# A change to a kernel

A Trainium2 kernel in raw Bass. Each change is traced through the code before it is run; then its result is given, and at the end why.

## The inputs

From the reference program:

~~~python
kernel_name = 'mk_flamingo_gated_d2_seqx_r2_d0c4ad'
~~~

The reference program's inputs, by name, type and shape:

~~~text
x: float32 [4, 1024, 1024]
ctx_2048: float32 [4, 1024, 1024]
g_xattn: float32 [2]
g_ffn: float32 [2]
L0_ffn_weight: float32 [1024, 1024]
L0_ffn_norm_weight: float32 [1024]
L1_ffn_router_w: float32 [1024, 8]
L1_ffn_Wa: float32 [8, 1024, 128]
L1_ffn_Wb: float32 [8, 128, 1024]
~~~

## The kernel

This version passes the check below. Parts that the changes do not touch are left out, as marked.

~~~python
from contextlib import ExitStack
import concourse.bass as bass
from concourse import mybir
P = 128
B, S, D = 4, 1024, 1024
TILES = B * S // P
PER_BATCH = S // P
KB = D // P
HALF = 512
E, RANK = 8, 128
HEAD_ROWS = 128
FP8_MAX, ACT_EPS, W_EPS = 448.0, 1e-4, 1e-6
# ... lines 13 to 20 left out
ROUND_FP8 = 1.5 * 2.0 ** 20
STEP_FP8 = 2.0 ** 20
FP8_MIN_NORMAL = 2.0 ** -6
EXP_MASK = 0x7F80
SPLIT7 = 2.0 ** 17 + 1.0
TINY = 1e-17
F32, F16, BF16 = mybir.dt.float32, mybir.dt.float16, mybir.dt.bfloat16
U32, U16 = mybir.dt.uint32, mybir.dt.uint16
ALU = mybir.AluOpType
ACT = mybir.ActivationFunctionType
AX = mybir.AxisListType
ds = bass.ds
FIRST, LAST = -10, TILES + 1
C_ABS, C_ROUND, C_FILL, C_MAX = 10, 9, 8, 19
PREP = 24
X_RING, C_RING = 7, 12
GROUPS, GROUP_ROWS, CHUNK = 16, 64, 8
HALF_CHUNK = CHUNK // 2
TABLE_STEPS = tuple(PER_BATCH * b - C_ABS for b in range(1, B))
C_GROUPS = ((0, 4), (4, 2), (6, 2), (8, 3), (11, 1))
# ... lines 41 to 47 stand in the diff
        self.sem, self.per = sem, per
    def at(self, tile, k=None, shift=0):
        return tile * self.per + (self.per * shift + (self.per if k is None else k))
def flamingo_two_layers(nc, x, ctx_in, g_xattn, g_ffn, w0, gamma, router_w, wa, wb, out):
    x_rows = x.rearrange("b s d -> (b s) d")
    c_rows = ctx_in.rearrange("b s d -> (b s) d")
    c_columns = ctx_in.rearrange("b (s r) (k q) -> b k s r q", s=GROUPS, k=KB)
    c_sets = ctx_in.rearrange("b (s r) (k q) -> b r s k q", s=GROUPS, k=KB)
    o_rows = out.rearrange("b s d -> (b s) d")
    x1_rows = nc.dram_tensor("x1_scratch", (B * S, D), F32, kind="Internal").ap()
    def rows(t, tile):
        return t[ds(tile * P, P), :]
    with ExitStack() as stack:
        def sb(name, shape, dt=F32):
            return stack.enter_context(nc.sbuf_tensor(name, shape, dt))
        def signal(name, per=1):
            return Signal(stack.enter_context(nc.semaphore(name)), per)
        def signals(name, n, per=1):
            return [signal(f"{name}{i}", per) for i in range(n)]
        tern = sb("tern", [P, KB, D], F16)
        wa_both = sb("wa_both", [P, 2, KB, D], F16)
        wa_hi, wa_lo = wa_both[:, 0], wa_both[:, 1]
        wb_hi, wb_lo = sb("wb_hi", [P, E, D], F16), sb("wb_lo", [P, E, D], F16)
        probs = sb("probs", [P, 2 * KB * D], F16)
        arena = [None, None] + [sb(f"arena{i}", [P, KB * D], F16) for i in range(2, 4)]
        slot = [sb(f"slot{i}", [P, D]) for i in range(14)]
# ... lines 74 to 76 left out
        neg_half, neg_one = sb("neg_half", [P, TILES]), sb("neg_one", [P, 1])
        half_pow = sb("half_pow", [P, 2])
        head_tab = sb("head_tab", [P, TILES, 3])
        row_tab = sb("row_tab", [P, TILES, 2])
        row_ab = sb("row_ab", [P, TILES])
        def lo_hi(t):
            v = t.bitcast(F16) if isinstance(t, bass.AP) else t[:].bitcast(F16)
            return v[:, 0:D], v[:, D:2 * D]
        tiny, used = sb("tiny", [P, 512]), [0]
        def small(n=1):
            used[0] += n
            return tiny[:, used[0] - n:used[0]]
        def quarters(ap):
            return ap.rearrange("p (a n) -> p a n", n=D)
        a2, a3 = quarters(arena[2][:].bitcast(F32)), quarters(arena[3][:].bitcast(F32))
        XP = [a2[:, i] for i in range(4)] + [a3[:, i] for i in range(3)]
        XS = a3[:, 3]
        XSTEP, CSTEP = [[t.bitcast(BF16)[:, i * D:(i + 1) * D] for i in range(2)] for t in (XS, slot[3][:])]
        XC = [slot[i] for i in range(3)]
        GSQ = slot[10]
        XQ = lo_hi(slot[5])
# ... lines 98 to 104 stand in the diff
        wide = slot[13][:, 384:HALF]
        W0T = slot[13][:, HALF:D].bitcast(F16)
# ... lines 107 to 118 stand in the diff
        apart = [small(2 * KB).rearrange("p (k two) -> p k two", two=2)[:, :, 0] for i in range(5)]
        xam, xrec, xsafe, xk = apart[0], apart[1], apart[2], apart[3:5]
        xt2 = small(KB)
        xdh, xdl = (slot[13][:, 192 + i * 32:224 + i * 32].rearrange("p (a k) -> p a k", a=4) for i in range(2))
        BK = PER_BATCH * KB
        own_block, csafe = slot[13][:, HALF:HALF + BK], slot[13][:, HALF + BK:HALF + 2 * BK]
        cjunk = slot[13][:, HALF + 2 * BK:HALF + 3 * BK]
        cam = slot[13][:, HALF + 3 * BK:HALF + 3 * BK + 2 * PER_BATCH].rearrange("p (b i) -> p b i", b=2)
        diag = slot[13][:, D - 2 * P:D].bitcast(F16).rearrange("p (b n) -> p b n", b=2)
        cham, crh, cbm, crb = small(PER_BATCH), small(PER_BATCH), small(), small()
        cmx, cown, crec, crk, cstep = small(), small(), small(), small(2), small(2)
        cdq, ct2, cdh, cdl = small(), small(), small(), small()
        ecol = small(B)
        wst, wfin = small(3 * KB), small(4)
        wsum, wmax = small(), small()
        wsc, winv, wam, winvs, wamp, wab, ocol, rcol = (
            small(), small(), small(3), small(3), small(3), small(),
            small(), small())
        ea, ec, eden, erec = (small(TILES) for i in range(4))
        esum = small(2)
        gmax, gone, groot, gsc, ginv, gq, wgate, c2col = (small() for i in range(8))
        X2, KX, T3, T4 = (slot[0], slot[1], slot[2]), slot[3], slot[5], slot[6]
        Y = T3
        Q2, Q2T = lo_hi(slot[7])
        QHL = (lo_hi(slot[8]), lo_hi(slot[9]))
        K2, V2 = ([arena[2][:, (4 * i + 2 * par) * D:(4 * i + 2 * par + 2) * D] for par in range(2)] for i in range(2))
        P2, T42 = [slot[i][:].bitcast(F16) for i in (12, 13)], slot[10][:].bitcast(F16)
        MT, HT = slot[11][:].bitcast(F16), slot[4][:].bitcast(F16)
# ... lines 147 to 149 left out
        KHL, VHL = [halves(k) for k in K2], [halves(v) for v in V2]
# ... lines 151 to 169 left out
        g_turn, g_spread = accs[0:1, 0, 0:P], accs[:, 1, 0:1]
        def blocks(ap):
            return ap.rearrange("p (k n) -> p k n", k=ap.shape[1] // P)
        def spread(ap, n=P):
            return ap.unsqueeze(2).to_broadcast([P, ap.shape[1], n])
        const_in, ids, gates, rw_in = signal("const_in", 16), signal("ids"), signal("gates"), signal("rw_in", 16)
        gsq, blocked = signal("gsq"), signal("blocked")
        c0_in, c_in = signals("c0_in", len(C_GROUPS), 16 * KB), signals("c_in", C_RING, 16 * CHUNK)
        ca_max, cf_wide, cf_spread = signal("ca_max"), signal("cf_wide", 2), signal("cf_spread")
        cf_d, cf_k, cf_diag, cf_tab = signal("cf_d", 12), signal("cf_k", 2), signal("cf_diag", 2), signal("cf_tab", 4)
        c_a, c_s, c_u, c_q = (signal(f"c_{n}") for n in ("a", "s", "u", "q"))
        c_fill, c_out = signal("c_fill", 2), signal("c_out", 2)
        x_in, x_st, x_rs, x_xc = (signals("x_in", 2, 16), signal("x_st", 4), signal("x_rs"),
                                        signal("x_xc"))
        x_am, x_k, x_v, x_s, x_u, x_q = (signal("x_am", 3), signal("x_k"), signal("x_v"), signal("x_s", 2), signal("x_u"),
                                         signal("x_q"))
        x_d, x_hi, x_lo, x_turned = signal("x_d", 3), signal("x_hi"), signal("x_lo"), signals("x_turned", 2, 32)
        mm1, e_x1, x1_out, e_st, e_sq, e_max = (signal("mm1"), signal("e_x1"), signal("x1_out", 16), signal("e_st"),
                                                signal("e_sq"), signal("e_max"))
        st_in, st_red = signals("st_in", 2, 16), signal("st_red")
# ... lines 190 to 198 stand in the diff
        l3_st, l3_p, l3_t, l3_hi, l3_lo = (signal("l3_st", 3), signal("l3_p", 3), signal("l3_t"), signal("l3_hi"),
                                           signal("l3_lo"))
        kx_in, k_hi, k_lo, k_turned = signal("kx_in", 16), signal("k_hi"), signal("k_lo"), signal("k_turned", 16)
        s_sc, s_mx, s_nb, s_exp, s_ri = (signal("s_sc", 8), signal("s_mx", 8), signal("s_nb", 8),
                                         signal("s_exp", 8), signal("s_ri", 16))
        s_ph, s_pl, s_pv, s_x3 = signal("s_ph", 8), signal("s_pl", 8), signal("s_pv", 2), signal("s_x3", 2)
        s_pt = signal("s_pt0", 16 * KB // 2), signal("s_pt1", 16 * KB // 2)
        l4_st, l4_p, l4_n, l4_t, l4_hi, l4_lo = (signal("l4_st", 3), signal("l4_p", 3), signal("l4_n", 4),
                                                 signal("l4_t"), signal("l4_hi"), signal("l4_lo"))
        m_turned, r_mm, r_d, r_exp, r_comb = (signal("m_turned", 16), signal("r_mm"), signal("r_d", 11),
                                              signal("r_exp"), signal("r_comb", 2))
        h_mm, h_s, h_hi, h_lo, h_turned = (signal("h_mm", 2), signal("h_s", 2), signal("h_hi", 2), signal("h_lo", 2),
                                           signal("h_turned", 16))
        h_part = signals("h_part", 2, 32)
        o_mm, o_x4, o_out = signal("o_mm", 2), signal("o_x4", 2), signal("o_out", 16)
        block = stack.enter_context(nc.Block())
        def weight_tile(kind, r):
            if kind == 0:
                return w0[ds(r * P, P), :]
            if kind == 1:
                return wa[:, ds(r * P, P), :].rearrange("e k r -> k e r")
            return wb[ds(r, 1), :, :].rearrange("e r n -> (e r) n")
        def weight_slot(t, kind):
            return t.rearrange("p (e r) -> p e r", e=E) if kind == 1 else t
        def after(eng, sig, tile, k=None):
            if tile >= 0:
                eng.wait_ge(sig.sem, sig.at(tile, k))
        def is_x(n):
            return 0 <= n < TILES
        def maxima_of(j):
            return [m for m in range(PER_BATCH, TILES) if j == (m - C_MAX + 1 if m < 2 * PER_BATCH else m - C_MAX)]
        def stats_of(j):
            return [t for t in range(2 * KB) if t * STAT_STEPS // (2 * KB) == j]
        def is_c(m, start=0):
            return start <= m < TILES
# ... lines 234 to 237 left out
        def load_c_columns(eng, m, count, k, sig):
            b, i = divmod(m, PER_BATCH)
            at = m % C_RING
            if at == C_RING - 1:
                ring, first = slot[4][:], 0
            else:
                ring, first = (tern, wb_hi, wb_lo)[at // 4][:].rearrange("p e n -> p (e n)").bitcast(F32), at % 4
# ... lines 245 to 257 left out
        def _(sp):
            def load_c(m):
# ... lines 260 to 262 left out
                after(sp, c_q, m + count - 1 - C_RING)
# ... lines 264 to 269 left out
            for n in range(X_EARLY):
                sp.dma_start(XP[n], rows(x_rows, n)).then_inc(x_in[n].sem, 16)
# ... lines 272 to 277 left out
            sp.dma_start(rw_raw, router_w.rearrange("(k p) e -> p k e", p=P)).then_inc(rw_in.sem, 16)
            def load_x(n):
                after(sp, x_xc, n - 2)
                if n >= X_RING:
                    sp.wait_ge(x1_out.sem, x1_out.at(n - X_RING))
                    sp.wait_ge(e_sq.sem, e_sq.at(n - X_RING))
                sp.dma_start(XP[n % X_RING], rows(x_rows, n)).then_inc(x_in[n % 2].sem, 16)
            def load_stat(t):
                kind, r = divmod(t, KB)
                after(sp, st_red, t - 2)
                sp.dma_start(weight_slot(WST[t % 2][:], kind + 1), weight_tile(kind + 1, r)).then_inc(st_in[t % 2].sem, 16)
            def load_sum(t):
                if t == 0:
                    sp.wait_ge(gsq.sem, 1)
                after(sp, s0_red, t - 1)
                if t < KB:
                    sp.dma_start(gamma_b[:], weight_tile(0, t)).then_inc(s0_in.sem, 16)
                else:
                    sp.dma_start(gamma_b[:], gamma.partition_broadcast(P)).then_inc(gamma_in.sem, 16)
            def load_prep(r):
# ... lines 298 to 311 stand in the diff
                after(sp, mm1, n - 2)
                for i in range(2):
                    sp.dma_start_transpose(blocks(XT[n % 2][i]), XHL[n % 2][i]).then_inc(x_turned[n % 2].sem, 16)
            def turn_w0(r):
                sp.wait_ge(w_tern.sem, w_tern.at(r))
                sp.dma_start_transpose(tern[:, :, r * P:(r + 1) * P], W0T).then_inc(w_turned.sem, 16)
            def store_x1(n):
                sp.wait_ge(e_x1.sem, e_x1.at(n))
                sp.dma_start(rows(x1_rows, n), XP[n % X_RING]).then_inc(x1_out.sem, 16)
            load_x(2)
            load_x(3)
            for n in range(X_EARLY):
                turn_x(n)
            for j in range(FIRST, LAST + 1):
                if is_x(j + 5) and j + 5 > 3:
                    load_x(j + 5)
                if is_c(j + C_MAX + 1, C_RING):
                    load_c(j + C_MAX + 1)
                for t in stats_of(j + 1):
                    load_stat(t)
                if is_x(j + 1) and j + 1 >= X_EARLY:
# ... lines 333 to 350 stand in the diff
                after(sp, k_lo, n - 1)
                sp.dma_start(KX[:], rows(c_rows, n)).then_inc(kx_in.sem, 16)
            def load_x1(n):
                if n >= 3:
                    sp.wait_ge(s_x3.sem, s_x3.at(n - 3))
                sp.dma_start(X2[n % 3][:], rows(x1_rows, n)).then_inc(xa_in[n % 3].sem, 16)
            def store_last(h):
                cols = slice(h * HALF, (h + 1) * HALF)
                sp.wait_ge(o_x4.sem, o_x4.at(TILES - 1, h + 1))
                sp.dma_start(rows(o_rows, TILES - 1)[:, cols], X3[(TILES - 1) % 2][:, cols]).then_inc(o_out.sem, 16)
            def turn_hidden_half(n, h):
                sp.wait_ge(h_hi.sem, h_hi.at(n, h + 1))
                sp.wait_ge(h_lo.sem, h_lo.at(n, h + 1))
                after(sp, o_mm, n - 1)
                for part in range(2):
                    first = part * KB + h * KB // 2
                    sp.dma_start_transpose(blocks(HT)[:, first:first + KB // 2], T42[:, first * P:(first + KB // 2) * P])\
                      .then_inc(h_part[h].sem, 16)
            def store_out(n):
                sp.wait_ge(o_x4.sem, o_x4.at(n))
                sp.dma_start(rows(o_rows, n), X3[n % 2]).then_inc(o_out.sem, 16)
# ... lines 372 to 397 left out
            for n in range(-2, TILES + 2):
# ... lines 399 to 415 left out
                if before and n - 2 < TILES - 1:
# ... lines 417 to 426 left out
            for h in range(2):
                turn_hidden_half(TILES - 1, h)
            for h in range(2):
                store_last(h)
            sp.wait_ge(o_out.sem, o_out.at(TILES))
        @block.gpsimd
        def _(pool):
# ... lines 434 to 447 left out
            def x_low(n):
                pool.wait_ge(x_q.sem, x_q.at(n))
# ... lines 450 to 454 left out
            def x_round(n):
# ... lines 456 to 458 left out
                pool.tensor_tensor(XQ[n % 2], XC[n % 3][:], XSTEP[n % 2], ALU.subtract).then_inc(x_q.sem, 1)
            def c_round(m):
                pool.wait_ge(c_u.sem, c_u.at(m))
                after(pool, c_fill, m - 2)
                pool.tensor_tensor(CQ[m % 2], C[m % C_RING], CSTEP[m % 2], ALU.subtract).then_inc(c_q.sem, 1)
# ... lines 464 to 476 left out
            def row_norms(k, first, count):
                cols = slice(first, first + count)
                pool.wait_ge(e_sq.sem, e_sq.at(first + count - 1))
# ... lines 480 to 486 left out
            def weight_factors():
                pool.wait_ge(wf_dve.sem, 10)
                pool.tensor_scalar(wamp[:], winvs[:], AMP, 1.0, ALU.mult, ALU.mult).then_inc(wf_pool.sem, 1)
# ... lines 490 to 501 left out
            for j in range(FIRST, LAST + 1):
# ... lines 503 to 514 left out
                if j == PREP - 1:
                    weight_factors()
                if j == PREP - 4:
                    weight_roots()
                if j == TILES - 1:
                    row_norms(0, 0, TILES - 2)
            row_norms(1, TILES - 2, 2)
# ... lines 522 to 530 left out
            def query_low(n):
                pool.wait_ge(l3_hi.sem, l3_hi.at(n))
                pool.tensor_tensor(QHL[n % 2][1], T3[:], QHL[n % 2][0], ALU.subtract).then_inc(l3_lo.sem, 1)
            def hidden_low(n, h):
                half = slice(h * HALF, (h + 1) * HALF)
                pool.wait_ge(h_hi.sem, h_hi.at(n, h + 1))
                pool.tensor_tensor(T4HL[1][:, half], T4[:, half], T4HL[0][:, half], ALU.subtract).then_inc(h_lo.sem, 1)
# ... lines 538 to 551 left out
            for n in range(-1, TILES + 1):
# ... lines 553 to 580 left out
        def _(act):
            def by_block(dst, src, factors, sig):
                for k in range(KB):
                    a = act.activation(dst[:, k * P:(k + 1) * P], src[:, k * P:(k + 1) * P], ACT.Identity,
                                       scale=factors[:, k:k + 1])
                a.then_inc(sig.sem, 1)
            def centre(n):
# ... lines 588 to 590 left out
                after(act, x_q, n - 3)
                act.activation(XC[n % 3][:], XP[n % X_RING], ACT.Identity, bias=xmv[:, i, 0:1], scale=-1.0)\
# ... lines 593 to 596 left out
            def x_high(n):
                act.wait_ge(x_q.sem, x_q.at(n))
# ... lines 599 to 601 left out
                by_block(XHL[n % 2][0], XQ[n % 2], xdh[:, n % 4], x_hi)
            def c_abs(m):
                b, i = divmod(m, PER_BATCH)
                if i == 0:
                    act.wait_ge(cf_k.sem, cf_k.at(b))
                after(act, c_q, m - 2)
                act.activation(CSTEP[m % 2], C[m % C_RING], ACT.Abs, scale=cstep[:, b % 2:b % 2 + 1]).then_inc(c_a.sem, 1)
            def c_evict(m, half):
                b, i = divmod(m, PER_BATCH)
                act.wait_ge(c_fill.sem, c_fill.at(m, half + 1))
                if i == 0:
                    after(act, mm1, (b - 1) * PER_BATCH - 1)
                r = i * CHUNK + half * HALF_CHUNK
                act.activation(w_out[b % 2][:, :, :, r:r + HALF_CHUNK], filled, ACT.Identity, scale=1.0 / FILL)\
                   .then_inc(c_out.sem, 1)
            def x1_square(n):
                act.wait_ge(e_st.sem, e_st.at(n))
                after(act, e_max, n - 1)
                act.activation(SQ, XP[n % X_RING], ACT.Square, bias=row_tab[:, n, 0:1],
# ... lines 621 to 631 stand in the diff
                   .then_inc(st_red.sem, 1)
            for n in range(X_EARLY):
                centre(n)
            for n in range(X_EARLY):
                x_scale(n)
            for n in range(X_EARLY):
                x_high(n)
            for j in range(FIRST, LAST + 1):
                if j == -5:
                    act.wait_ge(const_in.sem, 48)
                    act.activation(gate[:], gate_in[:], ACT.Tanh).then_inc(gates.sem, 1)
                    act.activation(GSQ[:], gamma_b[:], ACT.Square).then_inc(gsq.sem, 1)
                if j == PREP:
                    act.wait_ge(wf_pool.sem, 5)
                    act.wait_ge(mm1.sem, mm1.at(PREP - 1))
                    act.wait_ge(c_q.sem, c_q.at(TILES - 1))
                if j < 0 and is_c(j + C_ABS):
                    c_abs(j + C_ABS)
                if is_x(j + 1) and j + 1 >= X_EARLY:
                    x_high(j + 1)
                if is_x(j + 2) and j + 2 >= X_EARLY:
                    x_scale(j + 2)
                if is_c(j + C_FILL):
                    c_evict(j + C_FILL, 0)
                if is_x(j + 4) and j + 4 >= X_EARLY:
                    centre(j + 4)
                if is_c(j + C_FILL):
                    c_evict(j + C_FILL, 1)
                for t in stats_of(j):
                    weight_stat(t)
                if j >= 0 and is_c(j + C_ABS):
# ... lines 663 to 668 stand in the diff
            def key_high(n):
                act.wait_ge(kx_in.sem, kx_in.at(n))
                act.activation(KHL[n % 2][0], KX[:], ACT.Identity, scale=head_tab[:, n, 0:1]).then_inc(k_hi.sem, 1)
            def exp(n, c):
                act.wait_ge(s_mx.sem, s_mx.at(n, c + 1))
                act.activation(nbias[c % 2][:], nmx[c % 2][:], ACT.Identity, scale=head_tab[:, n, 1:2]).then_inc(s_nb.sem, 1)
                act.wait_ge(s_nb.sem, s_nb.at(n, c + 1))
                if c >= 2:
                    act.wait_ge(s_pl.sem, s_pl.at(n, c - 1))
                else:
                    after(act, s_pl, n - 1, KB - 1 + c)
                act.activation(PF[c % 2], sc[:, c % 2, :], ACT.Exp, bias=nbias[c % 2][:], scale=head_tab[:, n, 1:2],
                               accum_out=rsum[c % 2][:]).then_inc(s_exp.sem, 1)
            def prob_high(n, c):
                act.wait_ge(s_ri.sem, s_ri.at(n, 2 * c + 2))
                chunks = s_pt[c % 2]
                if n > 0 or c >= 2:
                    act.wait_ge(chunks.sem, chunks.at(n, 16 * (c // 2)))
                act.activation(PH[c % 2], PF[c % 2], ACT.Identity, scale=rinv[c % 2][:]).then_inc(s_ph.sem, 1)
            def query_full(n):
                act.wait_ge(l3_p.sem, l3_p.at(n))
                after(act, s2_y, n)
                act.activation(T3[:], X2[n % 3][:], ACT.Identity, bias=nb3[:], scale=rs3[:]).then_inc(l3_t.sem, 1)
# ... lines 692 to 695 left out
            def rows_full(n):
                act.wait_ge(l4_p.sem, l4_p.at(n))
                act.activation(T4[:], X3[n % 2], ACT.Identity, bias=nb4[:], scale=rs4[:]).then_inc(l4_t.sem, 1)
# ... lines 699 to 710 left out
            for n in range(-1, TILES + 1):
# ... lines 712 to 752 left out
        def _(pe):
# ... lines 754 to 758 left out
            def fill(m, half):
                b, i = divmod(m, PER_BATCH)
                if half == 0:
                    pe.wait_ge(c_q.sem, c_q.at(m))
# ... lines 763 to 767 left out
                    if m - C_FILL == PREP - 2:
                        pe.wait_ge(wf_dve.sem, 6)
                    if m - C_FILL == PREP - 1:
# ... lines 771 to 777 left out
                mm.then_inc(c_fill.sem, 1)
            def product(j, ks):
                w = j // PER_BATCH % 2
                hi, lo = XT[j % 2]
                for k in ks:
                    cols = slice(k * P, (k + 1) * P)
                    for lhs, rhs, start, stop in ((hi, w_hi[w], k == 0, False), (hi, w_lo[w], False, False),
# ... lines 785 to 790 left out
            for j in range(FIRST, TILES):
# ... lines 792 to 805 left out
                if j == PREP - 3:
# ... lines 807 to 810 left out
                if j == PREP - 2:
# ... lines 812 to 869 left out
            def router(n):
                pe.wait_ge(m_turned.sem, m_turned.at(n))
                after(pe, s2_x2, min(n + 2, TILES - 1))
# ... lines 873 to 878 left out
            def hidden(n, h, ks):
# ... lines 880 to 884 left out
                mm = three_pass_half((ACC_H0, ACC_H1)[h], h, MTHL[0], MTHL[1], wa_hi, wa_lo, ks)
                if ks[-1] == KB - 1:
                    mm.then_inc(h_mm.sem, 1)
            def output(n, h, ks):
                if ks[0] == 0:
# ... lines 890 to 892 left out
                    else:
                        after(pe, s2_x2, min(n + 3, TILES - 1))
                mm = three_pass_half((ACC_O0, ACC_O1)[h], h, HTHL[0], HTHL[1], wb_hi, wb_lo, ks)
                if ks[-1] == KB - 1:
                    mm.then_inc(o_mm.sem, 1)
            def output_last(h, ks):
                mm = three_pass_half((ACC_H0, ACC_O1)[h], h, HTHL[0], HTHL[1], wb_hi, wb_lo, ks)
                if ks[-1] == KB - 1:
                    mm.then_inc(o_mm.sem, 1)
            every, early, late = range(KB), range(KB // 2), range(KB // 2, KB)
            for n in range(-1, TILES + 1):
# ... lines 904 to 916 left out
                if before:
                    output(n - 2, 0, late)
# ... lines 919 to 931 left out
                if prev:
                    hidden(n - 1, 1, late)
# ... lines 934 to 937 left out
            pe.wait_ge(h_s.sem, h_s.at(TILES - 1, 1))
            output_last(0, early)
            pe.wait_ge(o_x4.sem, o_x4.at(TILES - 2))
            output_last(1, early)
            pe.wait_ge(h_part[1].sem, h_part[1].at(0))
            output_last(0, late)
            output_last(1, late)
        @block.vector
        def _(dve):
# ... lines 947 to 953 left out
            def x_mask(n):
                dve.wait_ge(x_v.sem, x_v.at(n))
                after(dve, x_q, n - 2)
                dve.tensor_scalar(XSTEP[n % 2].bitcast(U16), XC[n % 3][:].bitcast(U16)[:, 1::2], EXP_MASK, None,
                                  ALU.bitwise_and).then_inc(x_s.sem, 1)
            def x_step(n):
                s = XSTEP[n % 2]
                dve.wait_ge(x_s.sem, x_s.at(n, 1))
                dve.tensor_scalar(s, s, FP8_MIN_NORMAL, ROUND_FP8, ALU.max, ALU.mult).then_inc(x_s.sem, 1)
            def x_add(n):
                v = XC[n % 3][:]
                dve.wait_ge(x_s.sem, x_s.at(n))
                dve.tensor_tensor(v, v, XSTEP[n % 2], ALU.add).then_inc(x_u.sem, 1)
# ... lines 967 to 977 left out
            def x_stats(n):
# ... lines 979 to 981 left out
                row_stats(XP[n % X_RING], xst, xmv[:, i], x_st, n)
# ... lines 983 to 1003 left out
            def x_split(n, part):
                d, hi, lo = xsafe, xdh[:, n % 4], xdl[:, n % 4]
                if part == 0:
                    dve.scalar_tensor_tensor(out=xt2[:], in0=d, scalar=SPLIT7, in1=d, op0=ALU.mult,
                                             op1=ALU.subtract).then_inc(x_d.sem, 1)
                if part == 1:
                    dve.wait_ge(x_d.sem, x_d.at(n, 1))
                    dve.scalar_tensor_tensor(out=hi, in0=d, scalar=SPLIT7, in1=xt2[:], op0=ALU.mult,
                                             op1=ALU.subtract).then_inc(x_d.sem, 1)
                if part == 2:
                    dve.wait_ge(x_d.sem, x_d.at(n, 2))
                    dve.tensor_tensor(lo, d, hi, ALU.subtract).then_inc(x_d.sem, 1)
# ... lines 1016 to 1026 left out
            def c_factors(b):
# ... lines 1028 to 1035 left out
                dve.tensor_tensor_reduce(out=cjunk, in0=csafe, in1=own_block, scale=1.0, scalar=0.0, op0=ALU.mult,
# ... lines 1037 to 1050 left out
                dve.scalar_tensor_tensor(out=ct2[:], in0=cdq[:], scalar=SPLIT7, in1=cdq[:], op0=ALU.mult,
                                         op1=ALU.subtract).then_inc(cf_d.sem, 1)
                dve.wait_ge(cf_d.sem, cf_d.at(b, 10))
                dve.scalar_tensor_tensor(out=cdh[:], in0=cdq[:], scalar=SPLIT7, in1=ct2[:], op0=ALU.mult,
                                         op1=ALU.subtract).then_inc(cf_d.sem, 1)
                dve.wait_ge(cf_d.sem, cf_d.at(b, 11))
                dve.tensor_tensor(cdl[:], cdq[:], cdh[:], ALU.subtract).then_inc(cf_d.sem, 1)
                dve.wait_ge(cf_d.sem, cf_d.at(b, 12))
                turned = ident.rearrange("p (s k) -> p k s", k=KB)
                after(dve, c_fill, (b - 1) * PER_BATCH - 1)
                for part, col in enumerate((cdh, cdl)):
                    dve.tensor_scalar(diag[:, i, part * P:(part + 1) * P].rearrange("p (k s) -> p k s", k=KB), turned,
                                      col[:], FILL, ALU.mult, ALU.mult).then_inc(cf_diag.sem, 1)
                dve.wait_ge(cf_diag.sem, cf_diag.at(b))
            def finish_x1(n):
# ... lines 1066 to 1069 left out
                dve.scalar_tensor_tensor(out=XP[n % X_RING], in0=sc[:, n % 2, :], scalar=ecol[:, b:b + 1], in1=XP[n % X_RING],
# ... lines 1071 to 1073 left out
            def x1_max(n):
                dve.wait_ge(e_sq.sem, e_sq.at(n))
                dve.tensor_tensor_reduce(out=SQ, in0=SQ, in1=GSQ[:], scale=1.0, scalar=0.0, op0=ALU.mult,
# ... lines 1077 to 1096 left out
                dve.wait_ge(wf_dve.sem, 7)
                dve.tensor_scalar(wide[0:1, :], ones[0:1, :], wsum[0:1, :], None, ALU.mult).then_inc(wf_dve.sem, 1)
            def weight_factors():
                dve.wait_ge(wf_pe.sem, 2)
                dve.tensor_scalar(wsc[:], w_spread[:, 0:1], 1.0 / (D * D), SCALE_EPS, ALU.mult, ALU.max)
                dve.tensor_scalar(wam[:], w_spread[:, 1:4], TINY, None, ALU.max).then_inc(wf_dve.sem, 1)
                dve.wait_ge(wf_dve.sem, 9)
                dve.reciprocal(winv[:], wsc[:])
                dve.reciprocal(winvs[:], wam[:]).then_inc(wf_dve.sem, 1)
            def router_split():
                dve.wait_ge(wf_pool.sem, 5)
                dve.tensor_scalar(rw_hl[:, :, 0:E], rw_raw, wamp[:, 2:3], None, ALU.mult).then_inc(wf_dve.sem, 1)
                dve.wait_ge(wf_dve.sem, 11)
                dve.scalar_tensor_tensor(out=rw_hl[:, :, E:2 * E], in0=rw_raw, scalar=wamp[:, 2:3],
                                         in1=rw_hl[:, :, 0:E], op0=ALU.mult, op1=ALU.subtract).then_inc(wf_dve.sem, 1)
            def ternary_round(r):
                dve.wait_ge(w_n.sem, w_n.at(r))
                w = raw(0, r)
                dve.tensor_scalar(w, w, 1.0, -1.0, ALU.min, ALU.max).then_inc(w_clip.sem, 1)
                dve.wait_ge(w_clip.sem, w_clip.at(r))
# ... lines 1117 to 1126 stand in the diff
            for n in range(X_EARLY):
                x_stats(n)
            for n in range(X_EARLY):
                x_max(n)
                x_safe(n)
                x_recip(n)
                x_factor(n)
                for part in range(3):
                    x_split(n, part)
            for n in range(X_EARLY):
                x_mask(n)
                x_step(n)
                x_add(n)
            for m in range(PER_BATCH):
                c_max(m)
            dve.wait_ge(blocked.sem, 1)
            c_widest(0)
            c_factors(0)
            for j in range(FIRST, LAST + 1):
                next_x = is_x(j + 2) and j + 2 >= X_EARLY
                if j in TABLE_STEPS:
                    c_factors((j + C_ABS) // PER_BATCH)
                if j == PREP - 2:
                    weight_widest()
                if j == PREP - 1:
                    weight_factors()
                if j == PREP:
                    router_split()
                if next_x:
                    x_safe(j + 2)
                if is_c(j + C_ROUND):
                    c_step(j + C_ROUND)
                if next_x:
                    x_recip(j + 2)
                    x_split(j + 2, 0)
                    x_factor(j + 2)
                    x_split(j + 2, 1)
                if is_c(j + C_ROUND):
                    c_add(j + C_ROUND)
                if next_x:
                    x_split(j + 2, 2)
# ... lines 1168 to 1183 stand in the diff
                    x_max(j + 3)
                for m in maxima_of(j):
                    c_max(m)
                if SUM_FROM <= j < SUM_FROM + KB:
                    weight_sum(j - SUM_FROM)
                if j + 1 in TABLE_STEPS:
                    c_widest((j + 1 + C_ABS) // PER_BATCH)
                if j == STAT_STEPS - 1:
                    weight_sums()
            dve.tensor_scalar(eden[:], row_tab[:, :, 1], (1.0 + RMS_EPS) / D, RMS_EPS * LN_EPS, ALU.mult,
                              ALU.add).then_inc(g_dve.sem, 1)
            dve.wait_ge(g_dve.sem, 1)
            dve.reciprocal(erec[:], eden[:]).then_inc(g_dve.sem, 1)
            dve.wait_ge(g_dve.sem, 2)
            dve.wait_ge(e_max.sem, e_max.at(TILES - 1))
            dve.tensor_tensor_reduce(out=eden[:], in0=row_ab[:], in1=erec[:], scale=1.0, scalar=0.0, op0=ALU.mult,
                                     op1=ALU.max, accum_out=gmax[:]).then_inc(g_dve.sem, 1)
            dve.wait_ge(g_pe.sem, 1)
            dve.tensor_reduce(gone[0:1, :], g_turn, AX.X, ALU.max).then_inc(g_dve.sem, 1)
            dve.wait_ge(g_pool.sem, 5)
            dve.tensor_scalar(wide[0:1, :], ones[0:1, :], groot[0:1, :], None, ALU.mult).then_inc(g_dve.sem, 1)
            dve.wait_ge(g_pe.sem, 2)
            dve.tensor_scalar(gsc[:], g_spread, SCALE_EPS, None, ALU.max).then_inc(g_dve.sem, 1)
            dve.wait_ge(g_dve.sem, 6)
            dve.reciprocal(ginv[:], gsc[:]).then_inc(g_dve.sem, 1)
            dve.wait_ge(g_dve.sem, 7)
            dve.tensor_scalar(gq[:], ginv[:], QP, None, ALU.mult).then_inc(g_dve.sem, 1)
            dve.wait_ge(g_dve.sem, 8)
            dve.tensor_scalar(row_tab[:, :, 1], ec[:], gq[:], None, ALU.mult).then_inc(g_dve.sem, 1)
# ... lines 1213 to 1219 stand in the diff
            def quantise_full(n):
                dve.wait_ge(xa_in[n % 3].sem, xa_in[n % 3].at(n // 3))
                after(dve, l3_lo, n - 1)
                dve.scalar_tensor_tensor(out=Y[:], in0=X2[n % 3][:], scalar=row_tab[:, n, 0:1], in1=gamma_b[:],
                                         op0=ALU.add, op1=ALU.mult).then_inc(s2_y.sem, 1)
                dve.wait_ge(s2_y.sem, s2_y.at(n, 1))
                dve.tensor_scalar(Y[:], Y[:], row_tab[:, n, 1:2], ROUND_INT, ALU.mult, ALU.add).then_inc(s2_y.sem, 1)
            def quantise_round(n):
                dve.wait_ge(s2_y.sem, s2_y.at(n, 2))
                after(dve, s2_qt, n - 1)
                dve.tensor_scalar(Q2, Y[:], ROUND_INT, QP, ALU.subtract, ALU.min).then_inc(s2_y.sem, 1)
            def finish_x2(n):
                x = X2[n % 3]
                dve.wait_ge(s2_mm.sem, s2_mm.at(n))
                dve.scalar_tensor_tensor(out=x[:], in0=accs[:, ACC_TERN:ACC_TERN + 2, :].rearrange("p h n -> p (h n)"),
                                         scalar=c2col[:], in1=x[:], op0=ALU.mult, op1=ALU.add).then_inc(s2_x2.sem, 1)
                dve.wait_ge(s2_x2.sem, s2_x2.at(n))
                row_stats(x, st3, mv3, l3_st, n)
            def key_low(n):
                dve.wait_ge(k_hi.sem, k_hi.at(n))
                hi, lo = KHL[n % 2]
                dve.scalar_tensor_tensor(out=lo, in0=KX[:], scalar=head_tab[:, n, 0:1], in1=hi, op0=ALU.mult,
                                         op1=ALU.subtract).then_inc(k_lo.sem, 1)
# ... lines 1243 to 1245 left out
            def prob_low(n, c):
                dve.wait_ge(s_ph.sem, s_ph.at(n, c + 1))
                dve.scalar_tensor_tensor(out=PL[c % 2], in0=PF[c % 2], scalar=rinv[c % 2][:], in1=PH[c % 2],
                                         op0=ALU.mult, op1=ALU.subtract).then_inc(s_pl.sem, 1)
            def finish_x3(n, h):
# ... lines 1251 to 1254 left out
                dve.scalar_tensor_tensor(out=X3[n % 2][:, cols], in0=accs[:, ACC_V, :], scalar=head_tab[:, n, 2:3],
                                         in1=X2[n % 3][:, cols], op0=ALU.mult, op1=ALU.add).then_inc(s_x3.sem, 1)
# ... lines 1257 to 1262 left out
            def rows_low(n):
                dve.wait_ge(l4_hi.sem, l4_hi.at(n))
                dve.tensor_tensor(T4HL[1], T4[:], T4HL[0], ALU.subtract).then_inc(l4_lo.sem, 1)
            def route(n):
                k = [0]
                def step(ins):
# ... lines 1269 to 1273 left out
                step(dve.tensor_copy(lg0[:], accs[:, ACC_R, E:2 * E]))
                step(dve.tensor_tensor(lg1[:], accs[:, ACC_R, 0:E], lg0[:], ALU.add))
                step(dve.tensor_scalar(lgt[:], lg1[:], n4[:], rcol[:], ALU.mult, ALU.mult))
                step(dve.max(top8[:], lgt[:]))
                step(dve.tensor_scalar(lneg[:], top8[:, 0:1], -1.0, None, ALU.mult))
                step(dve.max_index(place[:], top8[:], lgt[:]))
                step(dve.tensor_copy(placef[:], place[:]))
                step(dve.tensor_scalar(lone[:], experts[:], placef[:, 0:1], None, ALU.is_equal))
                step(dve.scalar_tensor_tensor(out=lmask[:], in0=experts[:], scalar=placef[:, 1:2], in1=lone[:],
                                              op0=ALU.is_equal, op1=ALU.add))
                dve.wait_ge(r_exp.sem, r_exp.at(n))
                step(dve.tensor_tensor(lpick[:], lexp[:], lmask[:], ALU.mult))
                step(dve.tensor_reduce(lsum[:], lpick[:], AX.X, ALU.add))
# ... lines 1287 to 1297 left out
            def hidden_low(n, h):
                half = slice(h * HALF, (h + 1) * HALF)
                dve.wait_ge(h_hi.sem, h_hi.at(n, h + 1))
                dve.tensor_tensor(T4HL[1][:, half], T4[:, half], T4HL[0][:, half], ALU.subtract).then_inc(h_lo.sem, 1)
            def finish_x4(n, h):
# ... lines 1303 to 1305 left out
                bank = ((ACC_O0, ACC_O1) if n < TILES - 1 else (ACC_H0, ACC_O1))[h]
                dve.scalar_tensor_tensor(out=x[:, cols], in0=accs[:, bank, :], scalar=ocol[:], in1=x[:, cols],
                                         op0=ALU.mult, op1=ALU.add).then_inc(o_x4.sem, 1)
            for n in range(-2, TILES + 2):
# ... lines 1310 to 1370 left out
def kernel(**inputs):
# ... lines 1372 to 1377 left out
    for name in _INS:
        a = _np.ascontiguousarray(inputs[name])
        arrays[f"in_{name}"] = a
        args.append(nc.dram_tensor(f"in_{name}", a.shape, _mybir.dt.from_np(a.dtype), kind="ExternalInput").ap())
    args.append(nc.dram_tensor("out_0", (B, S, D), _mybir.dt.float32, kind="ExternalOutput").ap())
# ... lines 1383 to 1385 left out
~~~

## The check

Each version is built for the chip and then run in the instruction-level simulator with its race detector on. The run must end, and the outputs must be finite and agree with the reference within bounds. A version can fail by a data race, a semaphore race, a deadlock, NaN or inf, wrong values, a read of memory that it has not written, or a refusal by the build. The simulator fills memory that was never written with NaN and refuses most reads of bytes that still belong to an earlier tile.

## Change 1, to the kernel above

~~~diff
--- before.py
+++ after.py
@@ -41,7 +41,7 @@
 C_PAIRS = {12: 2, 13: 0, 14: 2, 15: 0}
 STAT_STEPS, SUM_FROM = 21, 13
 X_EARLY = 2
-PREP_TILES = (25, 26, 27)
+WB_STEPS = ((27, (0, 1)), (28, (2, 3, 4)), (29, (5, 6)), (30, (7,)))
 FILL = 2.0 ** 8
 class Signal:
     def __init__(self, sem, per):
@@ -98,7 +98,6 @@
         XHL = [lo_hi(slot[6]), lo_hi(slot[7])]
         XT = [lo_hi(slot[8]), lo_hi(slot[9])]
         WST = [slot[11], slot[12]]
-        RAW = [slot[11][:], slot[12][:], slot[3][:]]
         ident = slot[13][:, 0:P]
         rw_raw = slot[13][:, P:P + KB * E].rearrange("p (k e) -> p k e", k=KB)
         ones = slot[13][:, 256:256 + P]
@@ -107,12 +106,11 @@
         rings = [quarters(t[:].rearrange("p e n -> p (e n)").bitcast(F32)) for t in (tern, wb_hi, wb_lo)]
         C = [ring[:, i] for ring in rings for i in range(4)][:C_RING - 1] + [slot[4][:]]
         CQ = lo_hi(rings[2][:, 3])
-        RAW_EARLY = [rings[1][:, 2], rings[1][:, 3], rings[2][:, 2]]
-        RAW_LATE = [XP[tile % X_RING] for tile in PREP_TILES]
+        RAW = ((slot[11][:], slot[12][:]), (rings[2][:, 2], rings[2][:, 3]))
+        WB_RAW = [slot[3][:], slot[4][:], slot[2][:], XP[25 % X_RING], XP[26 % X_RING], slot[0][:], XP[27 % X_RING],
+                  slot[1][:]]
         def raw(kind, r):
-            if r % 2 == 0:
-                return RAW[kind]
-            return (RAW_EARLY if r < KB // 2 else RAW_LATE)[kind]
+            return RAW[r % 2][kind]
         w_both = [wa_both[:], probs[:].rearrange("p (t k n) -> p t k n", t=2, k=KB)]
         w_hi, w_lo = [w[:, 0] for w in w_both], [w[:, 1] for w in w_both]
         xst, xmv, xa_, xrstd = small(12), sb("xmv", [P, 2, 2]), small(2), small(4)
@@ -190,9 +188,10 @@
         s0_in, s0_red, gamma_in = signal("s0_in", 16), signal("s0_red"), signal("gamma_in", 16)
         wf_dve, wf_pe, wf_pool = signal("wf_dve"), signal("wf_pe"), signal("wf_pool")
         wf_root = signal("wf_root")
-        wp_in, w_n, w_clip, w_tern, w_turned = (signals("wp_in", 2, 48), signal("w_n"), signal("w_clip"), signal("w_tern"),
+        wp_in, w_n, w_clip, w_tern, w_turned = (signals("wp_in", 2, 32), signal("w_n"), signal("w_clip"), signal("w_tern"),
                                                 signal("w_turned", 16))
-        w_hi_set, w_lo_set = signal("w_hi_set", 2), signal("w_lo_set", 2)
+        wa_hi_set, wa_lo_set = signal("wa_hi_set"), signal("wa_lo_set")
+        wb_in, wb_hi_set, wb_lo_set = signals("wb_in", KB, 16), signal("wb_hi_set"), signal("wb_lo_set")
         g_pool, g_dve, g_pe, go = signal("g_pool"), signal("g_dve"), signal("g_pe"), signal("go")
         xa_in, s2_y, s2_qt, s2_mm, s2_x2 = (signals("xa_in", 3, 16), signal("s2_y", 3), signal("s2_qt", 16),
                                             signal("s2_mm"), signal("s2_x2"))
@@ -298,14 +297,22 @@
                 if r < 2:
                     sp.wait_ge(st_red.sem, st_red.at(2 * KB - 1))
                     sp.wait_ge(c_q.sem, c_q.at(TILES - 1))
+                    if r == 1:
+                        sp.wait_ge(c_fill.sem, c_fill.at(TILES - 1))
                 else:
-                    sp.wait_ge(w_lo_set.sem, w_lo_set.at(r - 2))
+                    sp.wait_ge(wa_lo_set.sem, wa_lo_set.at(r - 2))
                     sp.wait_ge(w_tern.sem, w_tern.at(r - 2))
-                if r == KB // 2 + 1:
-                    sp.wait_ge(x1_out.sem, x1_out.at(PREP_TILES[-1]))
-                    sp.wait_ge(e_sq.sem, e_sq.at(PREP_TILES[-1]))
-                for kind in range(3):
+                for kind in range(2):
                     sp.dma_start(weight_slot(raw(kind, r), kind), weight_tile(kind, r)).then_inc(wp_in[r % 2].sem, 16)
+            def load_wb(r):
+                if r < 2:
+                    sp.wait_ge(c_q.sem, c_q.at(TILES - 1))
+                elif r in (2, 5, 7):
+                    sp.wait_ge(x_q.sem, x_q.at({2: 29, 5: 30, 7: 31}[r]))
+                else:
+                    sp.wait_ge(x1_out.sem, x1_out.at({3: 25, 4: 26, 6: 27}[r]))
+                    sp.wait_ge(e_sq.sem, e_sq.at({3: 25, 4: 26, 6: 27}[r]))
+                sp.dma_start(WB_RAW[r], weight_tile(2, r)).then_inc(wb_in[r].sem, 16)
             def turn_x(n):
                 sp.wait_ge(x_hi.sem, x_hi.at(n))
                 sp.wait_ge(x_lo.sem, x_lo.at(n))
@@ -333,18 +340,20 @@
                     turn_x(j + 1)
                 if PREP <= j < PREP + KB:
                     turn_w0(j - PREP)
+                if j == TILES:
+                    sp.wait_ge(wb_lo_set.sem, wb_lo_set.at(KB - 1))
+                    sp.wait_ge(x1_out.sem, x1_out.at(2))
+                    for n in range(3):
+                        sp.dma_start(X2[n][:], rows(x1_rows, n)).then_inc(xa_in[n].sem, 16)
                 if is_x(j - 1):
                     store_x1(j - 1)
                 if SUM_FROM - 1 <= j < SUM_FROM + KB:
                     load_sum(j - SUM_FROM + 1)
-                for r in range(KB):
-                    late = 1 if r % 2 and r > KB // 2 else 2
-                    if j == PREP - late + r:
-                        load_prep(r)
-            sp.wait_ge(x1_out.sem, x1_out.at(TILES - 1))
-            for n in range(3):
-                sp.dma_start(X2[n][:], rows(x1_rows, n)).then_inc(xa_in[n].sem, 16)
-            sp.wait_ge(w_lo_set.sem, w_lo_set.at(KB - 1))
+                if PREP - 2 <= j < PREP - 2 + KB:
+                    load_prep(j - PREP + 2)
+                for step, tiles in WB_STEPS:
+                    for r in tiles if step == j else ():
+                        load_wb(r)
             sp.dma_start(KX[:], rows(c_rows, 0)).then_inc(kx_in.sem, 16)
             sp.wait_ge(go.sem, 1)
             def load_k(n):
@@ -621,11 +630,11 @@
                                accum_out=row_tab[:, n, 1:2]).then_inc(e_sq.sem, 1)
             def weight_high(r):
                 act.wait_ge(wp_in[r % 2].sem, wp_in[r % 2].at(r // 2))
-                if r >= KB // 2:
-                    act.wait_ge(w_lo_set.sem, w_lo_set.at(KB // 2 - 1))
                 act.activation(raw(0, r), raw(0, r), ACT.Identity, scale=winv[:]).then_inc(w_n.sem, 1)
-                act.activation(wa_hi[:, r, :], raw(1, r), ACT.Identity, scale=wamp[:, 0:1]).then_inc(w_hi_set.sem, 1)
-                act.activation(wb_hi[:, r, :], raw(2, r), ACT.Identity, scale=wamp[:, 1:2]).then_inc(w_hi_set.sem, 1)
+                act.activation(wa_hi[:, r, :], raw(1, r), ACT.Identity, scale=wamp[:, 0:1]).then_inc(wa_hi_set.sem, 1)
+            def output_high(r):
+                act.wait_ge(wb_in[r].sem, wb_in[r].at(0))
+                act.activation(wb_hi[:, r, :], WB_RAW[r], ACT.Identity, scale=wamp[:, 1:2]).then_inc(wb_hi_set.sem, 1)
             def weight_stat(t):
                 act.wait_ge(st_in[t % 2].sem, st_in[t % 2].at(t // 2))
                 act.activation(WST[t % 2][:], WST[t % 2][:], ACT.Square, accum_out=wst[:, KB + t:KB + t + 1])\
@@ -663,6 +672,9 @@
                     c_abs(j + C_ABS)
                 if PREP <= j < PREP + KB:
                     weight_high(j - PREP)
+                if TILES - 2 <= j < TILES:
+                    for r in range(KB // 2):
+                        output_high((j - TILES + 2) * KB // 2 + r)
                 if is_x(j - 1):
                     x1_square(j - 1)
             act.wait_ge(go.sem, 1)
@@ -1117,10 +1129,17 @@
                 after(dve, w_turned, r - 1)
                 dve.tensor_scalar(W0T, w, ROUND_INT, ROUND_INT, ALU.add, ALU.subtract).then_inc(w_tern.sem, 1)
             def weight_low(r):
-                dve.wait_ge(w_hi_set.sem, w_hi_set.at(r))
-                for kind, t, hi, col in ((1, wa_lo, wa_hi, 0), (2, wb_lo, wb_hi, 1)):
-                    dve.scalar_tensor_tensor(out=t[:, r, :], in0=raw(kind, r), scalar=wamp[:, col:col + 1], in1=hi[:, r, :],
-                                             op0=ALU.mult, op1=ALU.subtract).then_inc(w_lo_set.sem, 1)
+                dve.wait_ge(wa_hi_set.sem, wa_hi_set.at(r))
+                dve.scalar_tensor_tensor(out=wa_lo[:, r, :], in0=raw(1, r), scalar=wamp[:, 0:1], in1=wa_hi[:, r, :],
+                                         op0=ALU.mult, op1=ALU.subtract).then_inc(wa_lo_set.sem, 1)
+            def output_low(r):
+                dve.wait_ge(wb_hi_set.sem, wb_hi_set.at(r))
+                dve.scalar_tensor_tensor(out=wb_lo[:, r, :], in0=WB_RAW[r], scalar=wamp[:, 1:2], in1=wb_hi[:, r, :],
+                                         op0=ALU.mult, op1=ALU.subtract).then_inc(wb_lo_set.sem, 1)
+            def round_x(n):
+                x_mask(n)
+                x_step(n)
+                x_add(n)
             dve.wait_ge(ids.sem, 4)
             dve.tensor_reduce(own_block.rearrange("p (n k) -> p n k", k=KB),
                               ident.rearrange("p (n h k) -> p n k h", h=2, k=KB), AX.X, ALU.max).then_inc(blocked.sem, 1)
@@ -1168,16 +1187,19 @@
                 if PREP < j <= PREP + KB:
                     ternary_round(j - PREP - 1)
                     weight_low(j - PREP - 1)
+                if TILES - 1 <= j <= TILES:
+                    for r in range(KB // 2):
+                        output_low((j - TILES + 1) * KB // 2 + r)
+                if next_x and j >= PREP:
+                    round_x(j + 2)
                 if is_x(j + 4) and j + 4 >= X_EARLY:
                     x_stats(j + 4)
                 if is_x(j - 2):
                     if j == 2:
                         dve.wait_ge(gsq.sem, 1)
                     x1_max(j - 2)
-                if next_x:
-                    x_mask(j + 2)
-                    x_step(j + 2)
-                    x_add(j + 2)
+                if next_x and j < PREP:
+                    round_x(j + 2)
                 if is_x(j - 1):
                     finish_x1(j - 1)
                 if is_x(j + 3) and j + 3 >= X_EARLY:
@@ -1213,7 +1235,8 @@
             dve.tensor_scalar(c2col[:], gsc[:], wgate[:], None, ALU.mult).then_inc(g_dve.sem, 1)
             dve.wait_ge(g_dve.sem, 10)
             dve.wait_ge(gamma_in.sem, gamma_in.at(0))
-            dve.wait_ge(w_lo_set.sem, w_lo_set.at(KB - 1))
+            dve.wait_ge(wa_lo_set.sem, wa_lo_set.at(KB - 1))
+            dve.wait_ge(wb_lo_set.sem, wb_lo_set.at(KB - 1))
             dve.wait_ge(w_turned.sem, w_turned.at(KB - 1))
             dve.wait_ge(x1_out.sem, x1_out.at(TILES - 1))
             dve.tensor_copy(gmax[:], gq[:]).then_inc(go.sem, 1)
~~~

### Trace

1. Hunks in order.
- Constants: `PREP_TILES` goes, `WB_STEPS` comes.
- Buffers: `RAW` becomes two pairs by parity (slot 11/12; `rings[2][:, 2]`/`[:, 3]`). `WB_RAW` is eight buffers: slot 3, slot 4, slot 2, XP[4], XP[5], slot 0, XP[6], slot 1.
- Semaphores: `wp_in` per 32. `w_hi_set`/`w_lo_set` split into `wa_*` and `wb_*`. `wb_in` is eight semaphores.
- SP: `load_prep` moves two kinds, `load_wb` is new, `X2` loads move to j = 32, and the final `w_lo_set` wait moves there as `wb_lo_set`.
- ACT: `output_high` at j = 30, 31.
- DVE: `weight_low` is halved, `output_low` runs at j = 31, 32, and `round_x` moves earlier for j >= 24. The `go` waits name both low sets.

2. Counts. TILES = 32, KB = 8, PREP = 24, and j runs -10..33. `load_prep(r)` runs at j = 22..29. Two DMAs of 16 equal per = 32, and r + 2 shares the semaphore only after `wa_lo_set.at(r)` and `w_tern.at(r)`. Those follow the ACT reads that waited for `wp_in`. Counts are exact.

3. Do odd raw buffers overlap live data? `rings[2][:, 2]` is C ring 10, done at `c_q.at(31)`. `rings[2][:, 3]` is `CQ`, read by the PE fills. The added `c_fill.at(TILES - 1)` for r = 1 covers it. `fill(31)` belongs to step 31 - 8 = 23, and r = 1 loads at SP step 23 after `turn_x(24)`, so no visible cycle arises. r = 0 uses slots 11 and 12, `WST`, freed by `st_red.at(15)`.

4. Do `wb_lo` writes hit odd raw data? `wb_lo[:, 0:4]` is rings[2] quarters 0 and 1, free of raw. `wb_lo[:, 4:8]` is quarters 2 and 3, holding raw(0,7) and raw(1,7). `output_low(4..7)` runs at DVE step 32 after `ternary_round(7)` and `weight_low(7)` on the same FIFO queue. ACT's reads of those bytes precede `wa_hi_set.at(7)`, which DVE awaited. The write-after-read order holds.

5. `wb_hi` is written by ACT from step 30 on; it overlays C rings 4..7. `output_high(0)` waits `wb_in[0]`, whose load followed `c_q.at(31)`. Those ring readers are finished.

6. `WB_RAW` sources. Slot 3 is `CSTEP` and slot 4 is C ring 11: both finish with `c_q.at(31)`. Slot 2 is XC[2], last tile 29; slot 0 is XC[0], last 30; slot 1 is XC[1], last 31. The x_q waits name 29, 30, 31, matching r = 2, 5, 7. `x_round` is the final reader of XC after mask and add. XP: 25 % 7 = 4, 26 % 7 = 5, 27 % 7 = 6; the next users would be tiles 32..34, which do not exist. The last readers are the store and `x1_square`, so `x1_out` and `e_sq` are the right signals. Whether the x1_out values are exact is taken up in step 9.

7. Deadlock over steps 27..33? SP 29 `load_prep(7)` needs `wa_lo_set.at(5)`, DVE step 30. That needs w_n(5) (ACT 29, data from SP 27), w_turned(4) (SP 28) and `finish_x1(28)` in DVE 29 (turn from SP 27). SP 30 `turn_w0(6)` needs DVE 31's ternary, before `output_low(0..3)`. Those need ACT 30 and loads from SP 27, 28. ACT 31 `output_high(7)` needs the SP 30 load, whose x_q(31) rests on DVE 29's `round_x(31)`. SP 31 `turn_w0(7)` needs w_n(7), issued in ACT 31 before `output_high`. SP 32 waits `wb_lo_set.at(7)`, DVE 32, before `finish_x1(31)`. No cycle appears.

8. X2 loads at j = 32 overwrite slots 0..2. `wb_lo_set.at(7)` orders DVE's last reads and transitively ACT's. `x1_out.at(2)` = 48 was long passed, because `load_x(31)` at SP 26 already waited `x1_out.at(24)` = 400. `KX` into slot 3 follows the same wait. `round_x` moved before `x1_max` touches XC/XSTEP; x_v for j + 2 comes from ACT `x_scale(j + 2)`, ahead of `weight_high` in ACT's step. No new dependency backwards.

9. How many x1 stores are outstanding when `load_wb` waits? The loop runs `store_x1(j - 1)` before `load_wb`. Step 26 issues store 25, step 27 store 26, step 28 store 27. Then step 28 calls r = 3: `sp.wait_ge(x1_out.sem, x1_out.at({3: 25, ...}[r]))` with value 26 * 16 = 416. All stores use one semaphore, `.then_inc(x1_out.sem, 16)`. The last earlier SP wait on it is 400, at step 26. So 48 increments from stores 25, 26, 27 have been issued since that wait, and 416 counts only the first 16 of them.

10. Does anything order store 25's completion before store 26's? Store 26 waits only `e_x1.at(26)`, a DVE compute signal whose chain through mm1, x_turned and x_hi contains no x1_out wait in printed lines. `load_x` ends at n = 31 (SP 26). The intervening `load_prep`, `turn_w0` and `load_wb(0,1)` waits name semaphores other than x1_out. The Trainium skill's DMA page says completion is not FIFO per issuing engine, and that two in-flight DMAs sharing a semaphore can fill the count before the earlier one has landed. Hence, unless another wait covers store 25, 416 may be reached while it still reads XP[4], after which `load_wb(3)` overwrites it.

11. Did the code before do this? `load_x(j + 5)` waits `x1_out.at(j - 2)` ahead of `store_x1(j - 1)`: the newest issued store, exact. The removed r = 5 wait ran at step 24 - 1 + 5 = 28 and named tile 27, again the newest. The new r = 4 wait names 26 with 27 outstanding (432 against 448 issued), and r = 6 at step 29 names 27 with 28 outstanding. Three waits are thus inexact. `e_sq` only orders ACT's reader, not the store.

12. Remaining: `wb_in[r]` has one DMA each, waited at 16. `output_low` reads fp32 SBUF and fp16 SBUF and writes fp16 SBUF on DVE, legal as before. The `go` waits cover wa, wb, w_turned and x1_out.at(31), the exact final total. Values are computed by the same formulas.

13. Weighing: buffer aliases and engine progress close. The likely open place is the x1_out wait for tile 25 behind stores 26 and 27, met at SP step 28. Typical timing would give right data, since store 25 was issued two steps earlier, but the increments of the later stores land on the same semaphore. The forecast is a semaphore race, with the overwritten XP[4] as its consequence.

Verdict before the run: it fails with a semaphore race (chance of passing: 35 in 100).

### Result

The version failed with a semaphore race.

~~~text
SemaphoreRace: SP (I-671) waits for semaphore $154 x1_out >= 432, which can be met by SP (I-643) (incremented it to 432) and also by SP (I-660) (incremented it to 448): on hardware the wait may pass after either.
~~~

## Trying a fix

Step 11 found this fault: 432 is x1_out.at(26), the r = 4 wait of load_wb (I-671). I-643 is the store of tile 26, ending at 432, and I-660 that of tile 27, ending at 448, already issued. Steps 9 and 10 take up the wait at r = 3, which also names less than the total issued.

~~~diff
--- before.py
+++ after.py
@@ -311,5 +311,5 @@
                     sp.wait_ge(x_q.sem, x_q.at({2: 29, 5: 30, 7: 31}[r]))
                 else:
-                    sp.wait_ge(x1_out.sem, x1_out.at({3: 25, 4: 26, 6: 27}[r]))
+                    sp.wait_ge(x1_out.sem, x1_out.at(27))
                     sp.wait_ge(e_sq.sem, e_sq.at({3: 25, 4: 26, 6: 27}[r]))
                 sp.dma_start(WB_RAW[r], weight_tile(2, r)).then_inc(wb_in[r].sem, 16)
~~~

At step 28 the newest issued store is tile 27, so 448 counts every x1_out increment outstanding. Store 28 is issued after that wait, so the repeated 448 at r = 6 in step 29 is safe too. e_sq keeps its tile numbers. SP has already issued store 27, so the longer wait closes no cycle. The main risk is a fault in later steps that the first run never reached. Chance of passing: 85 in 100.

The patched version failed with a data race.

~~~text
RaceCondition: Single-core race (core 0)
WRITE(wb_lo) without proper synchronization with prior op READ(wb_lo) which is DVE instruction #792, but this WRITE is only synchronized with DVE instructions through #791.
Prior Instruction I-20102 : DVE TensorScalarPtr wait:S[w_turned]>=112 out=[dt.float16@slot13_set+1024:[[2048, 128], [1, 1024]]] in=[dt.float32@wb_lo_set+2048:[[4096, 128], [1, 1024]], 12582912, 12582912] op0=AluOpType.add reverse0=False op1=AluOpType.subtract reverse1=False apply_transpose=False is_tensor_scalar_addr=False is_scalar_tensor_tensor=False is_tensor_tensor_scan=False negate_second_output=False  update:S[w_tern]++1
[cut]
~~~

### A second try, on top of the first

The x1_out race is gone; the data race that it hid now shows. Instruction #792 (I-20102) waits w_turned >= 112, which is w_turned.at(6), so it is the last tensor_scalar of ternary_round(7). It reads raw(0, 7), rings[2][:, 2], at float32 offset 2048 of wb_lo. The change put that buffer there and let output_low(4) write wb_lo[:, 4, :] over it in the same DVE step, 32. The write waits only for wb_hi_set and is ordered through #791, the clip; step 4 took queue order as enough. A repair needs w_tern.at(7) before output_low(4). The same slip stands between weight_low(7), which reads raw(1, 7) in rings[2][:, 3], and output_low(6) and output_low(7), so wa_lo_set.at(7) is awaited at the same place.

~~~diff
--- before.py
+++ after.py
@@ -1134,4 +1134,7 @@
                                          op0=ALU.mult, op1=ALU.subtract).then_inc(wa_lo_set.sem, 1)
             def output_low(r):
+                if r == KB // 2:
+                    dve.wait_ge(w_tern.sem, w_tern.at(KB - 1))
+                    dve.wait_ge(wa_lo_set.sem, wa_lo_set.at(KB - 1))
                 dve.wait_ge(wb_hi_set.sem, wb_hi_set.at(r))
                 dve.scalar_tensor_tensor(out=wb_lo[:, r, :], in0=WB_RAW[r], scalar=wamp[:, 1:2], in1=wb_hi[:, r, :],
~~~

Both waits name the last increments, 8 of 8, of DVE instructions issued earlier in step 32, so they are exact and cannot close a cycle. They cover both quarters of rings[2] before wb_lo rows 4 to 7 are written; rows 0 to 3 touch quarters 0 and 1 only. The ACT accesses to the raw data are already ordered by w_n and wa_hi_set. A further race in the later phase or behind left-out lines remains possible. Chance of passing: 84 in 100.

The patched version passed the check.

The run passed, so the wait for 448 and the two waits in `output_low` together satisfy the check; the patched version was not run on a chip. The patch removes both reported races. It orders more than the buffers need: r = 3 needs only store 25 and r = 4 only store 26, yet both now await store 27. Only the read by `ternary_round(7)` was reported; no run tested the `wa_lo_set` wait alone.

## Why change 1 failed

The DMA page of the Trainium skill gives the rule: completion is not FIFO per issuing engine, and two DMAs in flight on one semaphore can fill a count before the earlier has landed. The first kernel named tile 27 at step 28, the newest store issued.

On a chip the wait can pass early: store 27's early engines can stand in for late ones of store 26, and the load into `WB_RAW[4]`, which is `XP[5]`, is then issued while that store may still read it. Both DMAs are issued from SP. Within one ring the load's later write comes after the store's earlier read, but nothing is ordered across engines. An overwrite therefore needs the read and the write of the same bytes to run on different engines, which no run here shows. `e_sq` orders only ACT's read.

The second fault has another rule: the check does not take place in DVE's queue as proof that an earlier read has finished before a later write to the same bytes. It wants a wait that orders the write after the reader's completion. The message does not show that a chip would let this write overtake the read, so the two waits in `output_low` are shown only to satisfy the check. The first kernel had one: for r >= 4 ACT waited for `w_lo_set.at(KB // 2 - 1)` before `w_hi_set`, on which the DVE writes wait, and odd raw data from r = 5 on lay in XP, outside `wb_lo`.

The trace in hindsight. The forecast of a semaphore race was right. Steps 9 to 11 decided it: store before `load_wb`, one shared semaphore, and "432 against 448 issued" for r = 4, exactly the reported pair. The consequence that step 13 added, an overwritten `XP[4]`, was not shown by any run.

Step 13 put the r = 3 wait for 416 first, and the message does not explain why it went unreported. In the patched version r = 3 and r = 4 wait for 448 with 448 issued. At r = 6 the total issued is 464, but store 28 is issued after SP has already waited for 448, so its increment is safe.

Step 4 closed a DVE overwrite by "the same FIFO queue" and concluded "The write-after-read order holds". The data race of the first try showed that the check does not accept this. Step 13's "buffer aliases and engine progress close" was therefore too broad as well. Steps 3 and 10 rest partly on left-out PE and DVE lines.

To carry over. When a buffer reload moves to a new place in a loop whose stores share one DMA semaphore, compare each wait value with the total already issued at that point in the issuing order. A smaller value is safe where the increments left uncounted are ordered after the counted ones, for example by an earlier wait between the stores. When a buffer moves under a tensor that is still to be written, see that a wait, direct or through another engine, or an explicit drain orders each overlapping write after the completion of the last reader; the check asks for such an order also when both are on one engine, as here on DVE.
